# A change to a kernel

A Trainium2 kernel in raw Bass. Each change is traced through the code before it is run; then its result is given, and at the end why.

## The inputs

From the reference program:

~~~python
kernel_name = 'mk_adj_resnorm_d2_adj_r2_fa58e3'
~~~

The reference program's inputs, by name, type and shape:

~~~text
x: float32 [128, 128, 128]
adj: float32 [128, 128]
L0_gnn_Wg0: float32 [128, 128]
L0_gnn_bg0: float32 [128]
L0_gnn_Wg1: float32 [128, 128]
L0_gnn_bg1: float32 [128]
L0_gnn_Wih: float32 [4, 512, 128]
L0_gnn_Whh: float32 [4, 512, 128]
L0_gnn_bih: float32 [4, 512]
L0_gnn_bhh: float32 [4, 512]
L1_gnn_W1: float32 [256, 128]
L1_gnn_b1: float32 [256]
L1_gnn_g1: float32 [256]
L1_gnn_be1: float32 [256]
L1_gnn_W2: float32 [128, 256]
L1_gnn_b2: float32 [128]
L1_gnn_g2: float32 [128]
L1_gnn_be2: float32 [128]
~~~

## The kernel

This version passes the check below. Parts that the changes do not touch are left out, as marked.

~~~python
import math
from contextlib import ExitStack
import numpy as np
import concourse.bass as bass
from concourse import mybir
F32 = mybir.dt.float32
F16 = mybir.dt.float16
F32R = mybir.dt.float32r
ALU = mybir.AluOpType
ACT = mybir.ActivationFunctionType
P = 128
BANK = 512
EPS = 1e-5
GB = 8
SKIPS = (2, 3, 4)
W_SCALE = 2.0 ** 6
A_SCALE = 2.0 ** 4
H_SCALE = 2.0 ** 14
GATES_FIRST = ("i", "g", "o")
GATES_NEXT = ("i", "g", "f", "o")
GATE_AT = {"i": 0, "f": 1, "g": 2, "o": 3}
LSTM_JOBS = [("lstm", 1, c) for c in range(2)] + [("lstm", p, k) for p in SKIPS for k in range(p)]
def gates_of(job):
    return GATES_FIRST if job[1] == 1 or job[2] == 0 else GATES_NEXT
def columns_of(job):
    return BANK if job[1] == 1 else GB * (P // job[1])
def matmul_us(columns, passes):
    return passes * (columns / 2.4 + 2.5) / 1e3
ROUNDED_US = 0.235
MIX_US = 2 * matmul_us(2 * P + 7, 1)
WIDE_US = 2 * matmul_us(2 * BANK, 1)
def vector_us(columns, rate=1):
    return (77 + columns / rate) / 960 - 0.01
def scalar_us(columns, pointers):
    return (51 + 93 * pointers + columns / 1.2) / 1e3
FRONT_PAIRED = 3
BACK_WIDE = 2
LAST_APART = True
def front_stage(paired=False):
    ops, bank_free = [], None
    for stage, parts, before in (("mix0", 4, None), ("lin0", 1, "mix0"), ("lin1", 4, "lin0"), ("mix1", 4, "lin1")):
# ... lines 42 to 57 left out
BANK_OF = {"i": 0, "g": 1, "f": 2, "o": 0}
def bank_of(job, gate):
    return 2 if gate == "o" and gates_of(job) == GATES_FIRST else BANK_OF[gate]
def bank_reader(job, gate):
    return [n for n in gates_of(job) if bank_of(job, n) == BANK_OF[gate]][-1]
# ... lines 63 to 121 left out
        after = ("back", "mixed_low", min(n, 1)) if wide else ("back", "z_stats", n - 1) if n else ("back", "mixed_low", 1)
# ... lines 123 to 141 left out
def count_signals():
    total, at = {}, {}
    for _, op, _, _ in front_stage() + lstm_stage() + back_stage():
        name = signal_of(op)
        if name:
            total[name] = total.get(name, 0) + 1
            at[op] = total[name]
    return total, at
EARLIER = {
# ... lines 151 to 160 left out
SIGNAL_US = {"PE": {"ACT": 0.21, "DVE": 0.2, "PE": 4.0}, "ACT": {"PE": 0.29, "DVE": 0.16},
             "DVE": {"PE": 0.18, "DVE": 0.13, "ACT": 0.13, "POOL": 0.16}, "POOL": {"DVE": 0.2}}
AHEAD = {("DVE", "odd"): 0.1, ("DVE", "even"): 0.1, ("DVE", "front"): 0.3, ("DVE", "back"): -0.15,
         ("ACT", "back"): 0.4}
AHEAD_KIND = {("ACT", "mix0", "out"): 0.75, ("ACT", "lin0", "out"): -0.05, ("ACT", "lstm", 3): 0.05,
              ("ACT", "back", "z_stored"): -0.15, ("DVE", "back", "residual"): 0.1, ("DVE", "back", "stats"): 0.05}
AHEAD_LAST = {("back", 3): 0.15, ("front", 1): 0.1, ("back", 1): -0.2, ("front", 0): -0.05, ("odd", 0): -0.05}
AHEAD_OP = {
# ... lines 169 to 280 left out
def ahead(engine, stream, op, from_last):
    kind = op[0][0:2] if isinstance(op[0], tuple) else op[0:2]
    return (AHEAD_OP.get((engine, stream, op), 0) + AHEAD.get((engine, stream), 0) + AHEAD_KIND.get((engine, *kind), 0)
            + AHEAD_LAST.get((stream, from_last), 0))
# ... lines 285 to 293 left out
    at = dict.fromkeys(queue, 0)
# ... lines 295 to 319 left out
def cut_order(halves):
    order = plan_order(halves)
    cuts = [t for t, q, op in order["PE"] if op == ("mix0", "product", 0, 0) and q % 2 == 0]
    chunks = {e: [[(q - 2 * k, op) for t, q, op in ops
                   if (k == 0 or t >= cuts[k]) and (k + 1 == len(cuts) or t < cuts[k + 1])]
                  for k in range(len(cuts))] for e, ops in order.items()}
    runs = [(k0, k1) for k0 in range(1, len(cuts)) for k1 in range(k0 + 1, len(cuts))
            if all(c[k] == c[k0] for c in chunks.values() for k in range(k0, k1))
            and all(q + 2 * k0 >= by for c in chunks.values() for q, op in c[k0] for by, _ in EARLIER.get(op, ()))]
    return chunks, max(runs, key=lambda r: r[1] - r[0])
def gnn_lstm_kernel(nc, x, adj, adjT, w0, b0_rep, w1, b1_rep, wih1, b_ih, b_hh, wr, gw1, gw2, vec1, vec2, out):
    HALVES = x.shape[0]
    GROUPS = HALVES // 2
    HW = GB * P
    CHUNKS = HALVES * 2
    PER, AT = count_signals()
    CHUNK_OF, (LOOP_FROM, LOOP_TO) = cut_order(HALVES)
    x1_dram = nc.dram_tensor("x1_kept", [HALVES, P, HW], F32, kind="Internal").ap()
    with ExitStack() as ctx:
        def sb(name, shape, dt=F32):
            return ctx.enter_context(nc.sbuf_tensor(name, shape, dt))
        def sem(name):
            return ctx.enter_context(nc.semaphore(name))
# ... lines 343 to 345 left out
        ident = sb("ident", [P, P])
# ... lines 347 to 362 left out
        small = sb("small", [P, 16])
# ... lines 364 to 366 left out
        x_front = sb("x_front", [P, 2, BANK])
        mixed = sb("mixed", [P, 2, BANK])
        h0T_at = nc.sbuf_base
        h0T = sb("h0T", [P, 2, BANK])
        h1_lo = nc.alloc_sbuf_tensor_at("h1_lo", [P, 2, BANK], F32R, offset=h0T_at)
        h1_hi = sb("h1_hi", [P, 2, BANK], F32R)
        def two(name, shape, dt=F32):
            return [sb(f"{name}{h}", shape, dt) for h in range(2)]
        h_hi = two("h_hi", [P, P, GB], F16)
        h_lo = two("h_lo", [P, P, GB], F16)
        s_hi = two("s_hi", [P, BANK], F16)
        s_lo = two("s_lo", [P, BANK], F16)
        acts = {n: two(f"gate_{n}", [P, BANK]) for n in "igfo"}
        cell = two("cell", [P, BANK])
        rows_sb = sb("rows_sb", [P, 2, BANK])
        normed_sb = sb("normed_sb", [P, 2, BANK])
        rows = rows_sb
        normed = normed_sb
        scaled = [mixed, h0T, x_front, rows_sb]
        shapes = (("bn", (GB, 6)), ("comb", (3, GB)), ("veps", (GB,)), ("rstd", (GB,)), ("mean_rstd", (GB,)))
        terms = {name: [sb(name, [P, *shape])[:]] for name, shape in shapes}
        for u in range(1, 4):
            at = 96 * (u - 1)
            for name, shape in shapes:
                size = math.prod(shape)
                t = acts["i"][0][:, at:at + size]
                terms[name].append(t.rearrange("p (a n) -> p a n", a=shape[0]) if len(shape) > 1 else t)
                at += size
        bn, comb, veps, rstd, mean_rstd = (terms[name] for name, _ in shapes)
# ... lines 396 to 399 left out
        gate_bank = [[ctx.enter_context(nc.psum_tensor(f"gate_bank{h}{n}", [P, BANK], F32)) for n in range(3)]
                     for h in range(2)]
        front_bank = ctx.enter_context(nc.psum_tensor("front_bank", [P, BANK], F32))
        back_bank = ctx.enter_context(nc.psum_tensor("back_bank", [P, BANK], F32))
        setup_bank = gate_bank[1][2]
        row_bank = [gate_bank[0][0:2], gate_bank[1][0:2], [gate_bank[0][2], gate_bank[1][2]],
                    [front_bank, back_bank]]
# ... lines 407 to 425 left out
        S = {name: [sem(f"{name}{h}") for h in range(2)] if name in lstm_signals else sem(name) for name in PER}
# ... lines 427 to 441 left out
        r_ready = sem("r_ready")
        r_split = sem("r_split")
        r_high = sem("r_high")
        w2_ready = sem("w2_ready")
        z2_full = [sem(f"z2_full{m}") for m in range(4)]
        z2_kept = [sem(f"z2_kept{m}") for m in range(4)]
        z2_early = sem("early_z2_moments")
        sem_bn2 = sem("bn2_step")
        sem_bn2_pow = sem("bn2_pow")
        y_scaled = [[sem(f"y_scaled{n}{u}") for u in range(4)] for n in range(2)]
        x1_back = sem("x1_back")
        x1_back_end = sem("x1_back_end")
        bn2_mean = sem("bn2_mean")
        y_full = [sem(f"y_full{u}") for u in range(4)]
        y_mom = [sem(f"y_moments{u}") for u in range(4)]
        y_rstd = [sem(f"y_rstd{u}") for u in range(4)]
        y_norm = [sem(f"y_normed{u}") for u in range(4)]
        y_last = sem("y_last_normed")
        y_here = sem("y_normed_by_vector")
        y_out = sem("y_stored")
        y_shift = [sem(f"y_shift{u}") for u in range(4)]
        def signal(ins, op, h):
            name = signal_of(op)
            ins.then_inc(S[name][h] if name in lstm_signals else S[name], 1)
        def wait(eng, op, g, h):
            name = signal_of(op)
            if name in lstm_signals:
                eng.wait_ge(S[name][h], g * PER[name] + AT[op])
            else:
                eng.wait_ge(S[name], g * (2 * PER[name]) + (h * PER[name] + AT[op]))
        def wait_earlier(eng, op, g, h, by):
            h_then = (h - by) % 2
            g_then = g + (h - by) // 2 if (h - by) // 2 else g
            if not (isinstance(g_then, int) and g_then < 0):
                wait(eng, op, g_then, h_then)
        def loads(g, h, extra=0):
            return g * 32 + (16 * h + 16 + extra)
        def run(eng, engine, emit):
            def chunk(k, at):
                for q, op in CHUNK_OF[engine][at]:
                    emit(op, k + q // 2 if q // 2 else k, q % 2)
            for k in range(LOOP_FROM):
                chunk(k, k)
            with eng.Fori(LOOP_FROM, LOOP_TO) as k:
                chunk(k, LOOP_FROM)
            for k in range(LOOP_TO, len(CHUNK_OF[engine])):
                chunk(k, k)
        def paired(g, h):
            return isinstance(g, int) and 2 * g + h < FRONT_PAIRED
        def wide(g, h):
            return isinstance(g, int) and 2 * g + h >= HALVES - BACK_WIDE
        def agg(n):
            both = rows[:, n, :].bitcast(F16)
            return both[:, 0:BANK], both[:, BANK:2 * BANK]
        def front_to(g, h, n):
            return back_bank if paired(g, h) and n == 1 else front_bank
        def back_to(g, h, n):
            return gate_bank[0][n - 1] if wide(g, h) and n else back_bank
# ... lines 500 to 502 left out
        TURN = 8
        FIRST_SPLIT, SPLIT = (7,), (2, 6, 7)
        FIRST_RELUS, RELU_ORDER = (0, 1, 2, 3, 4, 7, 5, 6), (2, 0, 1, 6, 3, 4, 7, 5)
        def split_parts(c, k, j):
            return 2 * k + j + 1 if isinstance(c, int) and c == 0 else (
                c * (2 * len(SPLIT)) + (2 * k + j + 1 - 2 * (len(SPLIT) - len(FIRST_SPLIT))))
        def turn_order(c):
            return (FIRST_SPLIT, FIRST_RELUS) if isinstance(c, int) and c == 0 else (SPLIT, RELU_ORDER)
        w2_hi, w2_lo = (acts["g"][0][:].bitcast(F16)[:, 2 * P * n:2 * P * (n + 1)].rearrange("p (j n) -> p j n", j=2)
                        for n in range(2))
        r_parts = [t[:].bitcast(F16) for t in (x_front, mixed, rows_sb)]
        z2_bank = [gate_bank[0][0], gate_bank[1][0], gate_bank[0][2], gate_bank[1][2]]
        LAST = HALVES // 4 - 1
        free_at_start = [z2_kept, y_full, y_norm]
        FIRST_LOADS, LOADS = 4, 8
        STAY_WARM = 20
        WARM_UP = 8
        block = ctx.enter_context(nc.Block())
        def scale_z2(eng, n, t, u):
            eng.wait_ge(y_full[u], 2 * t + 1)
            eng.tensor_scalar(scaled[u][:, n, :],
                              z[:, bass.ds(8 * t + (2 * u + n), 1), 0, :].rearrange("p o n -> p (o n)"),
                              small[:, 1:2], small[:, 2:3], ALU.mult, ALU.add).then_inc(y_scaled[n][u], 1)
        def flat(t):
            return t.rearrange("p a n -> p (a n)")
        def last_z_bank(n):
            return last_bank[(0, 2, 1, 3)[n]]
        def half_of(dram, g, h):
            if isinstance(g, int):
                return dram[2 * g + h]
            return dram[bass.ds(2 * g + h, 1)].rearrange("o p n -> p (o n)")
        def x1_at(g, h):
            return z[:, bass.ds(4 * g + 2 * h, 2), 1, :]
        @block.sync
        def _(sp):
            sp.dma_start(x_front[:, 0, :], x[0][:, 0:BANK]).then_inc(sem_x_first, 16)
            sp.dma_start(x_front[:, 1, :], x[0][:, BANK:2 * BANK]).then_inc(sem_x, 16)
            for dst, src in ((adj_sb[:], adj), (w0_sb[:], w0), (bias0[:], b0_rep),
                             (w1_sb[:], w1)):
# ... lines 542 to 547 left out
            def next_front(g, h):
                wait(sp, ("mix0", "product", 1, 3), g, h)
                g_next, h_next = (g, 1) if h == 0 else (g + 1, 0)
                sp.dma_start(flat(x_front[:]), half_of(x, g_next, h_next)).then_inc(sem_x, 16)
            def back(g, h, more=True):
                wait(sp, ("back", "normed", 1), g, h)
                sp.dma_start(half_of(x1_dram, g, h), flat(normed[:])).then_inc(sem_kept, 16)
                if more:
                    wait(sp, ("back", "z", 3), g, h)
                    g_next, h_next = (g, 1) if h == 0 else (g + 1, 0)
                    sp.dma_start(flat(rows[:]), half_of(x, g_next, h_next)).then_inc(sem_xb, 16)
# ... lines 559 to 570 left out
            sp.wait_ge(last_normed, 2)
            sp.dma_start(x1_dram[HALVES - 1], flat(normed[:])).then_inc(sem_kept, 16)
            sp.wait_ge(sem_kept, 16 * HALVES)
            def fetch_x1(g, h, signal):
                for c in range(2):
                    sp.wait_ge(z2_full[2 * h + c], g + 1)
                sp.dma_start(x1_at(g, h), half_of(x1_dram, g, h).rearrange("p (a n) -> p a n", a=2)
                             ).then_inc(signal, 16)
# ... lines 579 to 583 left out
            def store(t, u):
                g, h = 2 * t + u // 2, u % 2
                sp.wait_ge(y_norm[u], t + 2)
                sp.dma_start(half_of(out, g, h).rearrange("p (a n) -> p a n", a=2), x1_at(g, h)).then_inc(y_out, 16)
            with sp.Fori(0, LAST) as t:
# ... lines 589 to 594 left out
            for n in range(2):
                if n == 0:
                    sp.wait_ge(y_last, 1)
                else:
                    sp.wait_ge(y_here, 2)
                sp.dma_start(out[HALVES - 1][:, n * BANK:(n + 1) * BANK], z[:, CHUNKS - 2 + n, 1, :]
                             ).then_inc(y_out, 16)
            sp.wait_ge(y_out, 16 * (HALVES + 1))
        @block.gpsimd
        def _(pool):
            for pair in free_at_start:
                for s in pair:
                    pool.sem_inc(s, 1)
            nc.gpsimd.memset(ident[:], 0.0).then_inc(sem_ident, 1)
            nc.gpsimd.memset(neg_half[:], -0.5).then_inc(sem_ident, 1)
            pool.wait_ge(sem_ident, 2)
            nc.gpsimd.affine_select(out=ident[:], in_=ident[:], compare_op=ALU.not_equal, fill=1.0, base=0,
                                    pattern=[[-1, P]], channel_multiplier=1).then_inc(sem_ident, 1)
            pool.wait_ge(sem_degree, 4)
            nc.gpsimd.tensor_tensor(small[:, 3:4], small[:, 2:3], neg_half[:, 0:1], ALU.pow).then_inc(sem_setup_pool, 1)
            def emit(op, g, h):
                wait(pool, ("back", "moments", 2), g, h)
                signal(nc.gpsimd.tensor_tensor(rstd[0][:], veps[0][:], neg_half[:], ALU.pow), op, h)
            run(pool, "POOL", emit)
            for n in range(2):
                at = slice(4 * n, 4 * n + 4)
                pool.wait_ge(last_moments, 4 * n + 4)
                nc.gpsimd.tensor_tensor(rstd[0][:, at], veps[0][:, at], neg_half[:, at], ALU.pow).then_inc(last_rstd, 1)
            pool.wait_ge(sem_bn1, 2)
            nc.gpsimd.tensor_tensor(small[:, 6:8], small[:, 4:6], neg_half[:, 0:2], ALU.pow).then_inc(sem_bn1_pow, 1)
            for c in range(CHUNKS // TURN):
                split, relus = turn_order(c)
                for k, m in enumerate(split):
                    parts = r_parts[SPLIT.index(m)]
                    pool.wait_ge(r_ready, c * (2 * TURN) + (2 * relus.index(m) + 2))
                    if c > 1 or (c and m in FIRST_SPLIT):
                        pool.wait_ge(z2_full[m % 4], (c - 1) * (TURN // 4) + (m // 4 + 1))
                    for j in range(2):
                        nc.gpsimd.tensor_copy(parts[:, j, 0:BANK], z[:, c * TURN + m, j, :]).then_inc(r_high, 1)
                    for j in range(2):
                        pool.wait_ge(r_high, split_parts(c, k, j))
                        nc.gpsimd.tensor_tensor(parts[:, j, BANK:2 * BANK], z[:, c * TURN + m, j, :],
                                                parts[:, j, 0:BANK], ALU.subtract).then_inc(r_split, 1)
            pool.wait_ge(sem_bn2, 2)
            nc.gpsimd.tensor_tensor(small[:, 13:14], small[:, 12:13], neg_half[:, 0:1], ALU.pow).then_inc(sem_bn2_pow, 1)
            pool.wait_ge(sem_bn2, 3)
            for u in range(4):
                scale_z2(pool, 1, 0, u)
            def row_powers(t, u, at=slice(0, GB), seen=0):
                first_twice = 1 if u == 0 and not seen and not (isinstance(t, int) and t == 0) else 0
                done = t + 1 + first_twice + seen
                pool.wait_ge(y_mom[u], 4 * done)
                nc.gpsimd.tensor_tensor(rstd[u][:, at], veps[u][:, at], neg_half[:, at], ALU.pow).then_inc(y_rstd[u], 1)
                pool.wait_ge(y_rstd[u], done)
                nc.gpsimd.tensor_tensor(mean_rstd[u][:, at], comb[u][:, 2, at], rstd[u][:, at], ALU.mult
                                        ).then_inc(y_shift[u], 1)
            for u in range(4):
                if u == 0:
                    row_powers(0, 0, slice(0, 4))
                    row_powers(0, 0, slice(4, 8), 1)
                else:
                    row_powers(0, u)
                scale_z2(pool, 1, 1, u)
            for t in range(1, LAST + 1):
                for u in range(4):
                    if t < LAST:
                        pool.wait_ge(y_mom[u], 4 * (t + 1 + (u == 0)))
                        scale_z2(pool, 1, t + 1, u)
                    row_powers(t, u)
        def window(t, p, k):
            nw = P // p
            return t[:, k:k + p * (nw - 1) + 1:p, :]
        def by_node(t):
            return t.rearrange("p (w b) -> p w b", b=GB)
        @block.tensor
        def _(pe):
            mm = nc.tensor.matmul
            def keep_warm(bank, count):
                for _ in range(count):
                    mm(bank[:], s_hi[0][:, 0:P], s_hi[0][:], start=True, stop=True)
# ... lines 675 to 677 left out
            def emit(op, g, h):
                if op == ("lin0", "product", 0, 0) and isinstance(g, int) and (g, h) == (0, 0):
                    pe.wait_ge(sem_first, 16 * FIRST_LOADS)
                    mm(setup_bank[:, 0:P], bias0[:], adjT_sb[:], start=True, stop=True).then_inc(sem_setup_pe, 1)
                if isinstance(op[0], tuple):
                    lstm_product(op, g, h)
# ... lines 684 to 792 left out
                def high_part(dst, w, v, start):
                    mm(dst, w[0], v[0], start=start, stop=False)
                    mm(dst, w[1], v[0], start=False, stop=False)
# ... lines 796 to 835 left out
            for n in range(4):
# ... lines 837 to 840 left out
                mm(last_z_bank(n)[:], gw1_lo[:, n % 2, :], high, start=False, stop=False)
                mm(last_z_bank(n)[:], gw1_hi[:, n % 2, :], low, start=False, stop=True).then_inc(last_z, 1)
            keep_warm(warm_bank, STAY_WARM)
            pe.wait_ge(w2_ready, 3)
            def z2_turn(c):
                split, relus = turn_order(c)
                for m in range(TURN):
                    to = z2_bank[m % 4][:]
                    pe.wait_ge(z2_kept[m % 4], c * (TURN // 4) + (m // 4 + 1))
                    if m in split:
                        parts = r_parts[SPLIT.index(m)]
# ... lines 852 to 857 left out
                    else:
                        for j in range(2):
                            pe.wait_ge(r_ready, c * (2 * TURN) + (2 * relus.index(m) + j + 1))
                            last = mm(to, gw2_sb[:, j, :],
                                      z[:, bass.ds(c * TURN + m, 1), j, :].rearrange("p o n -> p (o n)"),
                                      start=(j == 0), stop=(j == 1))
                    last.then_inc(z2_full[m % 4], 1)
            z2_turn(0)
            with pe.Fori(1, CHUNKS // TURN) as c:
                z2_turn(c)
            def x1_rows(t, u, n, first):
                return mm(row_bank[u][n][:], ident[:],
                          z[:, bass.ds(8 * t + (2 * u + n), 1), 1, :].rearrange("p o n -> p (o n)"),
                          start=first, stop=not first, skip_group_check=True)
            def rows_out(t, u, x1_there=()):
                pe.wait_ge(y_norm[u], t + 1)
                for n in range(2):
                    to = row_bank[u][n]
                    pe.wait_ge(y_scaled[n][u], t + 1)
                    for b in range(4):
                        at = slice(b * P, (b + 1) * P)
                        if n in x1_there:
                            last = mm(to[:, at], scaled[u][:, n, at], ident[:], start=False, stop=(b == 3),
                                      skip_group_check=True)
                        else:
                            mm(to[:, at], scaled[u][:, n, at], ident[:],
                               start=(b == 0), stop=False, is_transpose=True, skip_group_check=True)
                    if n not in x1_there:
                        last = x1_rows(t, u, n, False)
                    last.then_inc(y_full[u], 1)
            pe.wait_ge(x1_back, 16 * (HALVES - 2))
            for u in range(2):
                pe.wait_ge(z2_kept[u], CHUNKS // 4 + 1)
            for u, n in ((0, 0), (0, 1), (1, 0)):
                x1_rows(0, u, n, True)
            for m in range(2, 4):
                pe.wait_ge(z2_kept[m], CHUNKS // 4 + 1)
            for u in range(4):
                rows_out(0, u, ((0, 1), (0,), (), ())[u])
            pe.wait_ge(x1_back_end, 32)
            with pe.Fori(1, HALVES // 4) as t:
                for u in range(4):
                    rows_out(t, u)
        @block.scalar
        def _(act):
            activation = nc.scalar.activation
            act.dma_start(adjT_sb[:], adjT).then_inc(sem_adjT, 16)
            act.wait_ge(sem_zeros, 1)
            activation(small[:, 0:1], s_hi[0][:, 0:1], ACT.Sigmoid)
            def weights_high(s):
                activation(w_hi[:, s], w_stage[:, s], ACT.Copy, scale=W_SCALE).then_inc(sem_high, 1)
            def first_weights():
                act.wait_ge(sem_wr, 16)
                weights_high(0)
            def other_weights():
                weights_high(1)
                weights_high(2)
                activation(gw1_hi[:], gw1_stage, ACT.Copy, scale=W_SCALE).then_inc(sem_high, 1)
            first_pair = {(0, ("mix1", "out", 1)): first_weights, (1, ("lin0", "out", 1)): other_weights}
            def emit(op, g, h):
                emit_one(op, g, h)
                if isinstance(g, int) and g == 0 and (h, op) in first_pair:
                    first_pair[h, op]()
# ... lines 921 to 969 left out
            for n in range(4):
                act.wait_ge(last_z_stats, n + 1)
                activation(z[:, CHUNKS - 2 + n // 2, n % 2, :], last_z_bank(n)[:], ACT.Identity,
                           bias=v1_sb[:, 0, n % 2:n % 2 + 1], scale=1.0 / (W_SCALE * A_SCALE)).then_inc(last_z_stored, 1)
            act.wait_ge(last_z_stored, 4)
            act.wait_ge(sem_loaded, 16 * LOADS)
            act.wait_ge(sem_bn1, 3)
            def relus(c):
                for m in turn_order(c)[1]:
                    for j in range(2):
                        at = z[:, bass.ds(c * TURN + m, 1), j, :].rearrange("p o n -> p (o n)")
                        activation(at, at, ACT.Relu, bias=small[:, 10 + j:11 + j], scale=small[:, 8 + j:9 + j]
                                   ).then_inc(r_ready, 1)
            relus(0)
            with act.Fori(1, CHUNKS // TURN) as c:
                relus(c)
            def normed_rows(t, u, sets=range(2)):
                for n in sets:
                    for b in range(4):
                        at = z[:, bass.ds(8 * t + (2 * u + n), 1), 1, b * P:(b + 1) * P]
                        ins = activation(at.rearrange("p o n -> p (o n)"), row_bank[u][n][:, b * P:(b + 1) * P],
                                         ACT.Identity, bias=mean_rstd[u][:, 4 * n + b:4 * n + b + 1],
                                         scale=rstd[u][:, 4 * n + b:4 * n + b + 1])
                return ins
            act.wait_ge(sem_bn2, 3)
            for t, u in ((0, 1), (0, 2), (0, 3), (1, 0)):
                act.wait_ge(y_full[u], 2 * t + 1)
                activation(scaled[u][:, 0, :], z[:, 8 * t + 2 * u, 0, :], ACT.Identity, bias=small[:, 2:3],
                           scale=small[:, 1:2]).then_inc(y_scaled[0][u], 1)
            for n in range(2):
                act.wait_ge(y_shift[0], n + 1)
                ins = normed_rows(0, 0, (n,))
            ins.then_inc(y_norm[0], 1)
            for u in range(1, 4):
                act.wait_ge(y_shift[u], 1)
                normed_rows(0, u).then_inc(y_norm[u], 1)
            with act.Fori(1, LAST) as t:
                for u in range(4):
                    act.wait_ge(y_shift[u], t + 1 + (u == 0))
                    normed_rows(t, u).then_inc(y_norm[u], 1)
            for u in range(4):
                act.wait_ge(y_shift[u], LAST + 1 + (u == 0))
                normed_rows(LAST, u, range(2) if u < 2 else range(1)).then_inc(y_last if u == 3 else y_norm[u], 1)
        @block.vector
        def _(dve):
            ve = nc.vector
            ve.memset(s_hi[0][:], 0.0).then_inc(sem_zeros, 1)
            dve.wait_ge(sem_adjT, 16)
            dve.wait_ge(sem_first, 16 * FIRST_LOADS)
            dve.wait_ge(sem_ident, 3)
            scratch = normed_sb
            ve.tensor_copy(ident16[:], ident[:])
            ve.tensor_tensor(scratch[:, 0, 0:P], adj_sb[:], ident[:], ALU.mult)
            ve.tensor_tensor(scratch[:, 0, P:2 * P], adj_sb[:], adjT_sb[:], ALU.add)
            ve.tensor_tensor(adj_sb[:], adj_sb[:], ident[:], ALU.add).then_inc(sem_degree, 1)
            dve.wait_ge(sem_degree, 1)
            ve.tensor_tensor(scratch[:, 1, 0:P], scratch[:, 0, P:2 * P], scratch[:, 0, 0:P], ALU.subtract
                             ).then_inc(sem_degree, 1)
            dve.wait_ge(sem_degree, 2)
            ve.reduce_sum(small[:, 1:2], scratch[:, 1, 0:P], mybir.AxisListType.X).then_inc(sem_degree, 1)
            dve.wait_ge(sem_degree, 3)
            ve.tensor_scalar_add(small[:, 2:3], small[:, 1:2], 1.0).then_inc(sem_degree, 1)
            dve.wait_ge(sem_setup_pe, 1)
            ve.tensor_copy(bias0[:], setup_bank[:, 0:P]).then_inc(sem_degree, 1)
            dve.wait_ge(sem_degree, 5)
            def over4(t):
                return t[:].unsqueeze(1).broadcast_to([P, 4, P])
            def split_input_weights():
                dve.wait_ge(sem_loaded, 16 * LOADS)
                ve.tensor_copy(wih1_hi[:], wih1_stage).then_inc(sem_wih, 1)
                dve.wait_ge(sem_wih, 1)
                ve.tensor_tensor(wih1_lo[:], wih1_stage, wih1_hi[:].bitcast(F32), ALU.subtract).then_inc(sem_wih, 1)
                ve.tensor_tensor(lstm_bias[:], lstm_bias[:], bhh_sb[:], ALU.add).then_inc(sem_setup, 1)
                dve.wait_ge(sem_setup_pool, 1)
                ve.tensor_scalar(normed_sb[:, 1, P:2 * P], ident[:], small[:, 3:4], None, ALU.mult).then_inc(sem_setup, 1)
            def split_weights(s):
                if s == 0:
                    dve.wait_ge(sem_wr, 16)
                dve.wait_ge(sem_high, s + 1)
                for m in range(2):
                    last = ve.scalar_tensor_tensor(out=w_lo[:, s, m, :], in0=w_stage[:, s, m, :], scalar=W_SCALE,
                                                   in1=w_hi[:, s, m, :], op0=ALU.mult, op1=ALU.subtract)
                last.then_inc(sem_split, 1)
            def prepare_back():
                dve.wait_ge(sem_high, 4)
                ve.scalar_tensor_tensor(out=gw1_lo[:], in0=gw1_stage, scalar=W_SCALE, in1=gw1_hi[:], op0=ALU.mult,
                                        op1=ALU.subtract).then_inc(sem_split, 1)
            def scale_ahat():
                dve.wait_ge(sem_setup_pe, 2)
                ve.tensor_scalar(ahatT[:], setup_bank[:, 0:P], small[:, 3:4], A_SCALE, ALU.mult, ALU.mult).then_inc(sem_ahat, 1)
            first_half = {
                ("lin0", "biased", 1): split_input_weights,
# ... lines 1062 to 1067 left out
            def emit(op, g, h):
# ... lines 1069 to 1088 left out
                if isinstance(g, int) and (g, h) == (0, 0) and op in first_half:
                    first_half[op]()
            def row_stats(t, bn_t, n):
                for b in range(4):
                    last = ve.bn_stats(bn_t[:, 4 * n + b, :], t[:, b * P:(b + 1) * P])
                return last
            def row_moments(bn_t, comb_t, veps_t, step):
                mean_e, m2_e, mean_o, m2_o = (bn_t[:, :, n] for n in (1, 2, 4, 5))
                apart, m2, mean = (comb_t[:, n, :] for n in range(3))
# ... lines 1098 to 1107 left out
            def normalize(src, dst, comb_t, rstd_t, n):
                for b in range(4 * n, 4 * n + 4):
                    at = slice(b * P, (b + 1) * P)
                    last = ve.tensor_scalar(flat(dst[:])[:, at], flat(src[:])[:, at], comb_t[:, 2, b:b + 1],
                                            rstd_t[:, b:b + 1], ALU.subtract, ALU.mult)
                return last
            def back_rows(op, g, h):
# ... lines 1115 to 1136 left out
                elif what == "mixed_low":
                    wait(dve, ("back", "mixed", n), g, h)
                    high, low = agg(n)
                    ins = ve.tensor_tensor(low, back_to(g, h, n)[:], high, ALU.subtract)
# ... lines 1141 to 1182 left out
            def early_aggregate(j):
                ve.bn_aggr(mv[:, j, :], z_moments[:, j, 0:CHUNKS - 2, :].rearrange("p c s -> p (c s)")
                           ).then_inc(early_moments, 1)
            wait(dve, ("back", "z_stats", 3), GROUPS - 1, 0)
            dve.wait_ge(sem_x, 16 * HALVES)
            for n in range(2):
                at = slice(4 * n, 4 * n + 4)
                dve.wait_ge(last_tokens, n + 1)
                ve.scalar_tensor_tensor(out=rows[:, n, :], in0=last_mix_bank[n][:], scalar=1.0 / H_SCALE,
                                        in1=x_front[:, n, :], op0=ALU.mult, op1=ALU.add).then_inc(last_residual, 1)
                dve.wait_ge(last_residual, n + 1)
                row_stats(rows[:, n, :], bn[0], n).then_inc(last_moments, 1)
                for step in range(3):
                    dve.wait_ge(last_moments, 4 * n + step + 1)
                    row_moments(bn[0][:, at, :], comb[0][:, :, at], veps[0][:, at], step).then_inc(last_moments, 1)
            dve.wait_ge(sem_kept, 16 * (HALVES - 1))
            for n in range(2):
                dve.wait_ge(last_rstd, n + 1)
                normalize(rows, normed, comb[0], rstd[0], n).then_inc(last_normed, 1)
            for n in range(2):
                early_aggregate(n)
# ... lines 1204 to 1211 left out
            for n in range(4):
                dve.wait_ge(last_z, n + 1)
                ve.bn_stats(z_moments[:, n % 2, CHUNKS - 2 + n // 2, :], last_z_bank(n)[:]).then_inc(last_z_stats, 1)
            dve.wait_ge(early_moments, 3)
            dve.wait_ge(last_z_stats, 4)
            for j in range(2):
                last = ve.bn_aggr(mv[:, j, :], z_moments[:, j, :, :].rearrange("p c s -> p (c s)")[:, 6 * (CHUNKS - 2) - 3:])
            last.then_inc(sem_bn1, 1)
            dve.wait_ge(sem_bn1, 1)
            scale = 1.0 / (W_SCALE * A_SCALE)
            ve.tensor_scalar(small[:, 4:6], mv[:, 0:2, 1], scale ** 2, EPS, ALU.mult, ALU.add).then_inc(sem_bn1, 1)
            ve.scalar_tensor_tensor(out=small[:, 14:16], in0=mv[:, 0:2, 0], scalar=-scale, in1=v1_sb[:, 0, :],
                                    op0=ALU.mult, op1=ALU.subtract).then_inc(bn1_mean, 1)
            dve.wait_ge(bn1_mean, 1)
            ve.tensor_tensor(small[:, 12:14], small[:, 14:16], v1_sb[:, 1, :], ALU.mult).then_inc(bn1_mean, 1)
            dve.wait_ge(bn1_mean, 2)
            dve.wait_ge(sem_bn1_pow, 1)
            ve.tensor_tensor(small[:, 8:10], small[:, 6:8], v1_sb[:, 1, :], ALU.mult)
            for j in range(2):
                last = ve.scalar_tensor_tensor(out=small[:, 10 + j:11 + j], in0=small[:, 12 + j:13 + j],
                                               scalar=small[:, 6 + j:7 + j], in1=v1_sb[:, 2, j:j + 1],
                                               op0=ALU.mult, op1=ALU.add)
            last.then_inc(sem_bn1, 1)
            ve.tensor_scalar(gw2_sb[:], gw2_sb[:], W_SCALE, None, ALU.mult).then_inc(w2_ready, 1)
            dve.wait_ge(w2_ready, 1)
            ve.tensor_copy(w2_hi, gw2_sb[:]).then_inc(w2_ready, 1)
            dve.wait_ge(w2_ready, 2)
            ve.tensor_tensor(w2_lo, gw2_sb[:], w2_hi, ALU.subtract).then_inc(w2_ready, 1)
            def z2_stats(c, m):
                dve.wait_ge(z2_full[m], c + 1)
                return ve.bn_stats(z_moments[:, 0, bass.ds(4 * c + m, 1), :].rearrange("p o s -> p (o s)"), z2_bank[m][:])
            def keep_z2(c, m):
                ve.tensor_scalar(z[:, bass.ds(4 * c + m, 1), 0, :].rearrange("p o n -> p (o n)"),
                                 z2_bank[m][:], 1.0 / W_SCALE, v2_sb[:, 0:1], ALU.mult, ALU.add).then_inc(z2_kept[m], 1)
            def z2_triples(c):
                return z_moments[:, 0, :, :].rearrange("p c s -> p (c s)")[:, max(6 * c - 3, 0):]
            def early_z2(c0, c1, turn):
                dve.wait_ge(z2_early, 3 * turn + 1)
                ve.bn_aggr(mv[:, 0, :], z2_triples(c0)[:, 0:6 * (c1 - c0) + (3 if c0 else 0)]).then_inc(z2_early, 1)
                dve.wait_ge(z2_early, 3 * turn + 2)
                ve.memset(z_moments[:, 0, c1 - 1, 3:4], float(BANK * c1))
                ve.tensor_copy(z_moments[:, 0, c1 - 1, 4:5], mv[:, 0, 0:1])
                ve.tensor_scalar(z_moments[:, 0, c1 - 1, 5:6], mv[:, 0, 1:2], float(BANK * c1), None, ALU.mult
                                 ).then_inc(z2_early, 1)
            QUARTERS = CHUNKS // 4
# ... lines 1257 to 1277 left out
            dve.wait_ge(z2_early, 7)
            ve.bn_aggr(mv[:, 0, :], z2_triples(CHUNKS - 4)).then_inc(sem_bn2, 1)
            dve.wait_ge(sem_bn2, 1)
            ve.tensor_scalar(small[:, 12:13], mv[:, 0, 1:2], 1.0 / W_SCALE ** 2, EPS, ALU.mult, ALU.add
                             ).then_inc(sem_bn2, 1)
            ve.scalar_tensor_tensor(out=small[:, 14:15], in0=mv[:, 0, 0:1], scalar=-1.0 / W_SCALE, in1=v2_sb[:, 0:1],
                                    op0=ALU.mult, op1=ALU.subtract).then_inc(bn2_mean, 1)
            dve.wait_ge(bn2_mean, 1)
            ve.tensor_tensor(small[:, 15:16], small[:, 14:15], v2_sb[:, 1:2], ALU.mult).then_inc(bn2_mean, 1)
            keep_z2(QUARTERS - 1, 3)
            dve.wait_ge(bn2_mean, 2)
            dve.wait_ge(sem_bn2_pow, 1)
            ve.tensor_tensor(small[:, 1:2], small[:, 13:14], v2_sb[:, 1:2], ALU.mult)
            ve.scalar_tensor_tensor(out=small[:, 2:3], in0=small[:, 15:16], scalar=small[:, 13:14], in1=v2_sb[:, 2:3],
                                    op0=ALU.mult, op1=ALU.add).then_inc(sem_bn2, 1)
            def row_steps(bn_t, comb_t, veps_t, step):
                mean_e, m2_e, mean_o, m2_o = (bn_t[:, :, n] for n in (1, 2, 4, 5))
                apart, m2, minus_mean = (comb_t[:, n, :] for n in range(3))
                if step == 0:
                    ve.scalar_tensor_tensor(out=m2, in0=m2_e, scalar=P * EPS, in1=m2_o, op0=ALU.add, op1=ALU.add)
                    return ve.tensor_tensor(apart, mean_e, mean_o, ALU.subtract)
                if step == 1:
                    ve.scalar_tensor_tensor(out=minus_mean, in0=apart, scalar=-0.5, in1=mean_o, op0=ALU.mult,
                                            op1=ALU.subtract)
                    return ve.scalar_tensor_tensor(out=veps_t, in0=apart, scalar=0.25, in1=apart, op0=ALU.mult,
                                                   op1=ALU.mult)
                return ve.scalar_tensor_tensor(out=veps_t, in0=m2, scalar=1.0 / P, in1=veps_t, op0=ALU.mult,
                                               op1=ALU.add)
            def row_terms(t, u, scaled_next, sets=range(2), seen=0):
                first_twice = 1 if u == 0 and not seen and not (isinstance(t, int) and t == 0) else 0
                at = slice(4 * sets[0], 4 * sets[-1] + 4)
                for n in sets:
                    dve.wait_ge(y_full[u], 2 * t + n + 2)
                    last = row_stats(row_bank[u][n], bn[u], n)
                last.then_inc(y_mom[u], 1)
                for step in range(3):
                    dve.wait_ge(y_mom[u], 4 * (t + first_twice + seen) + step + 1)
                    row_steps(bn[u][:, at, :], comb[u][:, :, at], veps[u][:, at], step).then_inc(y_mom[u], 1)
                    if step == 1 and scaled_next:
                        scale_z2(dve, 0, *scaled_next)
            dve.wait_ge(sem_bn2, 3)
            scale_z2(dve, 0, 0, 0)
            row_terms(0, 0, None, (0,))
            row_terms(0, 0, None, (1,), 1)
            for u in range(1, 4):
                row_terms(0, u, (1, u))
            with dve.Fori(1, LAST) as t:
                for u in range(4):
                    row_terms(t, u, (t + 1, u))
            for u in range(4):
                row_terms(LAST, u, None)
            for u in range(2, 4):
                dve.wait_ge(y_shift[u], LAST + 1)
                for b in range(4):
                    last = ve.tensor_scalar(z[:, 8 * LAST + 2 * u + 1, 1, b * P:(b + 1) * P],
                                            row_bank[u][1][:, b * P:(b + 1) * P], rstd[u][:, 4 + b:5 + b],
                                            mean_rstd[u][:, 4 + b:5 + b], ALU.mult, ALU.add)
                last.then_inc(y_here, 1)
        return nc
INPUTS = ("x", "adj", "adjT", "w0", "b0_rep", "w1", "b1_rep", "wih1", "b_ih", "b_hh", "wr", "gw1", "gw2",
          "vec1", "vec2")
def kernel(**inputs):
# ... lines 1340 to 1364 left out
    for name in INPUTS:
        arrays[f"in_{name}"] = np.ascontiguousarray(laid[name])
        args.append(nc.dram_tensor(f"in_{name}", arrays[f"in_{name}"].shape, F32, kind="ExternalInput").ap())
    out = nc.dram_tensor("out", (nb // GB, P, GB * P), F32, kind="ExternalOutput").ap()
# ... lines 1369 to 1372 left out
~~~

## The check

Each version is built for the chip and then run in the instruction-level simulator with its race detector on. The run must end, and the outputs must be finite and agree with the reference within bounds. A version can fail by a data race, a semaphore race, a deadlock, NaN or inf, wrong values, a read of memory that it has not written, or a refusal by the build. The simulator fills memory that was never written with NaN and refuses most reads of bytes that still belong to an earlier tile. The race detector takes semaphore waits and drains, with what follows from them, as order. Queue order serves between TensorE's matmuls and transposes, except in the row-tile case below; on another engine it does not order a compute instruction's write after an earlier compute instruction's read, whatever the distance. It also counts as data races, when nothing orders them, two engines on one PSUM bank and 32-partition quadrant, reads included; two matmuls from different row tiles of one tiling mode into one bank and quadrant; and two Pool instructions in which different Q7 cores both read or both write the same 16 partitions, the cores being counted from each operand's start partition. A wait on an engine's compute instruction covers its earlier compute instructions. Most reads of SBUF or PSUM bytes last written under another tensor's name are refused, padding included.

## Change 1, to the kernel above

~~~diff
--- before.py
+++ after.py
@@ -382,7 +382,7 @@
         normed_sb = sb("normed_sb", [P, 2, BANK])
         rows = rows_sb
         normed = normed_sb
-        scaled = [mixed, h0T, x_front, rows_sb]
+        scale_diag, shift_diag, ones = (h0T[:, 0, n * P:(n + 1) * P] for n in range(3))
         shapes = (("bn", (GB, 6)), ("comb", (3, GB)), ("veps", (GB,)), ("rstd", (GB,)), ("mean_rstd", (GB,)))
         terms = {name: [sb(name, [P, *shape])[:]] for name, shape in shapes}
         for u in range(1, 4):
@@ -448,7 +448,7 @@
         z2_early = sem("early_z2_moments")
         sem_bn2 = sem("bn2_step")
         sem_bn2_pow = sem("bn2_pow")
-        y_scaled = [[sem(f"y_scaled{n}{u}") for u in range(4)] for n in range(2)]
+        z2_terms = sem("z2_terms_ready")
         x1_back = sem("x1_back")
         x1_back_end = sem("x1_back_end")
         bn2_mean = sem("bn2_mean")
@@ -513,16 +513,11 @@
         r_parts = [t[:].bitcast(F16) for t in (x_front, mixed, rows_sb)]
         z2_bank = [gate_bank[0][0], gate_bank[1][0], gate_bank[0][2], gate_bank[1][2]]
         LAST = HALVES // 4 - 1
-        free_at_start = [z2_kept, y_full, y_norm]
+        free_at_start = [z2_kept, y_norm]
         FIRST_LOADS, LOADS = 4, 8
         STAY_WARM = 20
         WARM_UP = 8
         block = ctx.enter_context(nc.Block())
-        def scale_z2(eng, n, t, u):
-            eng.wait_ge(y_full[u], 2 * t + 1)
-            eng.tensor_scalar(scaled[u][:, n, :],
-                              z[:, bass.ds(8 * t + (2 * u + n), 1), 0, :].rearrange("p o n -> p (o n)"),
-                              small[:, 1:2], small[:, 2:3], ALU.mult, ALU.add).then_inc(y_scaled[n][u], 1)
         def flat(t):
             return t.rearrange("p a n -> p (a n)")
         def last_z_bank(n):
@@ -637,9 +632,6 @@
                                                 parts[:, j, 0:BANK], ALU.subtract).then_inc(r_split, 1)
             pool.wait_ge(sem_bn2, 2)
             nc.gpsimd.tensor_tensor(small[:, 13:14], small[:, 12:13], neg_half[:, 0:1], ALU.pow).then_inc(sem_bn2_pow, 1)
-            pool.wait_ge(sem_bn2, 3)
-            for u in range(4):
-                scale_z2(pool, 1, 0, u)
             def row_powers(t, u, at=slice(0, GB), seen=0):
                 first_twice = 1 if u == 0 and not seen and not (isinstance(t, int) and t == 0) else 0
                 done = t + 1 + first_twice + seen
@@ -648,18 +640,12 @@
                 pool.wait_ge(y_rstd[u], done)
                 nc.gpsimd.tensor_tensor(mean_rstd[u][:, at], comb[u][:, 2, at], rstd[u][:, at], ALU.mult
                                         ).then_inc(y_shift[u], 1)
-            for u in range(4):
-                if u == 0:
-                    row_powers(0, 0, slice(0, 4))
-                    row_powers(0, 0, slice(4, 8), 1)
-                else:
-                    row_powers(0, u)
-                scale_z2(pool, 1, 1, u)
+            row_powers(0, 0, slice(0, 4))
+            row_powers(0, 0, slice(4, 8), 1)
+            for u in range(1, 4):
+                row_powers(0, u)
             for t in range(1, LAST + 1):
                 for u in range(4):
-                    if t < LAST:
-                        pool.wait_ge(y_mom[u], 4 * (t + 1 + (u == 0)))
-                        scale_z2(pool, 1, t + 1, u)
                     row_powers(t, u)
         def window(t, p, k):
             nw = P // p
@@ -869,21 +855,24 @@
                 return mm(row_bank[u][n][:], ident[:],
                           z[:, bass.ds(8 * t + (2 * u + n), 1), 1, :].rearrange("p o n -> p (o n)"),
                           start=first, stop=not first, skip_group_check=True)
+            def shift_in(to, stop=False):
+                for b in range(4):
+                    last = mm(to[:, b * P:(b + 1) * P], ones, shift_diag, start=False, stop=stop and b == 3,
+                              skip_group_check=True)
+                return last
+            def z2_rows(t, u, n, b, stop):
+                at = slice(b * P, (b + 1) * P)
+                return mm(row_bank[u][n][:, at],
+                          z[:, 8 * t + 2 * u + n, 0, at], scale_diag,
+                          start=False, stop=stop, skip_group_check=True)
             def rows_out(t, u, x1_there=()):
                 pe.wait_ge(y_norm[u], t + 1)
                 for n in range(2):
-                    to = row_bank[u][n]
-                    pe.wait_ge(y_scaled[n][u], t + 1)
+                    if n not in x1_there:
+                        x1_rows(t, u, n, True)
+                    shift_in(row_bank[u][n])
                     for b in range(4):
-                        at = slice(b * P, (b + 1) * P)
-                        if n in x1_there:
-                            last = mm(to[:, at], scaled[u][:, n, at], ident[:], start=False, stop=(b == 3),
-                                      skip_group_check=True)
-                        else:
-                            mm(to[:, at], scaled[u][:, n, at], ident[:],
-                               start=(b == 0), stop=False, is_transpose=True, skip_group_check=True)
-                    if n not in x1_there:
-                        last = x1_rows(t, u, n, False)
+                        last = z2_rows(t, u, n, b, b == 3)
                     last.then_inc(y_full[u], 1)
             pe.wait_ge(x1_back, 16 * (HALVES - 2))
             for u in range(2):
@@ -892,10 +881,20 @@
                 x1_rows(0, u, n, True)
             for m in range(2, 4):
                 pe.wait_ge(z2_kept[m], CHUNKS // 4 + 1)
-            for u in range(4):
-                rows_out(0, u, ((0, 1), (0,), (), ())[u])
+            pe.wait_ge(z2_terms, 2)
+            for b in range(4):
+                z2_rows(0, 0, 0, b, False)
+            pe.wait_ge(z2_terms, 3)
+            for n in range(2):
+                if n:
+                    for b in range(4):
+                        z2_rows(0, 0, n, b, False)
+                shift_in(row_bank[0][n], True).then_inc(y_full[0], 1)
+            rows_out(0, 1, (0,))
+            for u in range(2, 4):
+                rows_out(0, u)
             pe.wait_ge(x1_back_end, 32)
-            with pe.Fori(1, HALVES // 4) as t:
+            for t in range(1, HALVES // 4):
                 for u in range(4):
                     rows_out(t, u)
         @block.scalar
@@ -983,22 +982,16 @@
             relus(0)
             with act.Fori(1, CHUNKS // TURN) as c:
                 relus(c)
-            def normed_rows(t, u, sets=range(2)):
-                for n in sets:
-                    for b in range(4):
-                        at = z[:, bass.ds(8 * t + (2 * u + n), 1), 1, b * P:(b + 1) * P]
-                        ins = activation(at.rearrange("p o n -> p (o n)"), row_bank[u][n][:, b * P:(b + 1) * P],
-                                         ACT.Identity, bias=mean_rstd[u][:, 4 * n + b:4 * n + b + 1],
-                                         scale=rstd[u][:, 4 * n + b:4 * n + b + 1])
+            def normed_rows(t, u, first=0, count=GB):
+                for k in range(first, first + count):
+                    n, b = k // 4, k % 4
+                    at = z[:, bass.ds(8 * t + (2 * u + n), 1), 1, b * P:(b + 1) * P]
+                    ins = activation(at.rearrange("p o n -> p (o n)"), row_bank[u][n][:, b * P:(b + 1) * P],
+                                     ACT.Identity, bias=mean_rstd[u][:, k:k + 1], scale=rstd[u][:, k:k + 1])
                 return ins
-            act.wait_ge(sem_bn2, 3)
-            for t, u in ((0, 1), (0, 2), (0, 3), (1, 0)):
-                act.wait_ge(y_full[u], 2 * t + 1)
-                activation(scaled[u][:, 0, :], z[:, 8 * t + 2 * u, 0, :], ACT.Identity, bias=small[:, 2:3],
-                           scale=small[:, 1:2]).then_inc(y_scaled[0][u], 1)
             for n in range(2):
                 act.wait_ge(y_shift[0], n + 1)
-                ins = normed_rows(0, 0, (n,))
+                ins = normed_rows(0, 0, 4 * n, 4)
             ins.then_inc(y_norm[0], 1)
             for u in range(1, 4):
                 act.wait_ge(y_shift[u], 1)
@@ -1009,7 +1002,7 @@
                     normed_rows(t, u).then_inc(y_norm[u], 1)
             for u in range(4):
                 act.wait_ge(y_shift[u], LAST + 1 + (u == 0))
-                normed_rows(LAST, u, range(2) if u < 2 else range(1)).then_inc(y_last if u == 3 else y_norm[u], 1)
+                normed_rows(LAST, u, 0, GB if u < 2 else 4).then_inc(y_last if u == 3 else y_norm[u], 1)
         @block.vector
         def _(dve):
             ve = nc.vector
@@ -1232,6 +1225,7 @@
                                                scalar=small[:, 6 + j:7 + j], in1=v1_sb[:, 2, j:j + 1],
                                                op0=ALU.mult, op1=ALU.add)
             last.then_inc(sem_bn1, 1)
+            ve.memset(ones, 1.0).then_inc(z2_terms, 1)
             ve.tensor_scalar(gw2_sb[:], gw2_sb[:], W_SCALE, None, ALU.mult).then_inc(w2_ready, 1)
             dve.wait_ge(w2_ready, 1)
             ve.tensor_copy(w2_hi, gw2_sb[:]).then_inc(w2_ready, 1)
@@ -1303,29 +1297,30 @@
                                                    op1=ALU.mult)
                 return ve.scalar_tensor_tensor(out=veps_t, in0=m2, scalar=1.0 / P, in1=veps_t, op0=ALU.mult,
                                                op1=ALU.add)
-            def row_terms(t, u, scaled_next, sets=range(2), seen=0):
+            def row_terms(t, u, sets=range(2), seen=0, between=()):
                 first_twice = 1 if u == 0 and not seen and not (isinstance(t, int) and t == 0) else 0
                 at = slice(4 * sets[0], 4 * sets[-1] + 4)
                 for n in sets:
-                    dve.wait_ge(y_full[u], 2 * t + n + 2)
+                    dve.wait_ge(y_full[u], 2 * t + n + 1)
                     last = row_stats(row_bank[u][n], bn[u], n)
                 last.then_inc(y_mom[u], 1)
                 for step in range(3):
                     dve.wait_ge(y_mom[u], 4 * (t + first_twice + seen) + step + 1)
                     row_steps(bn[u][:, at, :], comb[u][:, :, at], veps[u][:, at], step).then_inc(y_mom[u], 1)
-                    if step == 1 and scaled_next:
-                        scale_z2(dve, 0, *scaled_next)
+                    if between:
+                        between[step]()
             dve.wait_ge(sem_bn2, 3)
-            scale_z2(dve, 0, 0, 0)
-            row_terms(0, 0, None, (0,))
-            row_terms(0, 0, None, (1,), 1)
+            for k, to in enumerate((scale_diag, shift_diag)):
+                ve.tensor_scalar(to, ident[:], small[:, 1 + k:2 + k], None, ALU.mult).then_inc(z2_terms, 1)
+            row_terms(0, 0, (0,))
+            row_terms(0, 0, (1,), 1)
             for u in range(1, 4):
-                row_terms(0, u, (1, u))
+                row_terms(0, u)
             with dve.Fori(1, LAST) as t:
                 for u in range(4):
-                    row_terms(t, u, (t + 1, u))
+                    row_terms(t, u)
             for u in range(4):
-                row_terms(LAST, u, None)
+                row_terms(LAST, u)
             for u in range(2, 4):
                 dve.wait_ge(y_shift[u], LAST + 1)
                 for b in range(4):
~~~

### Trace

1. The diff, hunk by hunk.
- `scaled` goes; `scale_diag`, `shift_diag`, `ones` become columns 0:128, 128:256, 256:384 of `h0T[:, 0]`, whose bytes also carry the name `h1_lo`.
- `y_scaled` is replaced by the semaphore `z2_terms`.
- `y_full` loses its starting increment; `scale_z2` is deleted.
- Pool loses `wait_ge(sem_bn2, 3)`, its `scale_z2` calls and an extra `y_mom` wait.
- PE gains `shift_in` and `z2_rows`; `rows_out` becomes x1, shift, z2; (0,0) is written out with `z2_terms` waits; `Fori` becomes a Python loop.
- ACT: `normed_rows` takes `first`, `count`; the four scaling activations and the `sem_bn2` wait go.
- DVE: `memset(ones, 1.0)`; two `tensor_scalar` build the diagonals; the `y_full` wait drops by one.

2. Arithmetic. A matmul gives `lhsT.T @ rhs`. `z2_rows` gives out[m, n] = sum_k z[k, m]·scale_diag[k, n] = z[n, m]·small[n, 1]. `shift_in` gives sum_k 1·shift_diag[k, n] = small[n, 2]. The sum is the transpose of z·small[:,1] + small[:,2], which `scale_z2` and the transposes produced. The values match the old formula.

3. Operands. All three views are F32 [128,128] in SBUF, and `z` slot 0 is indexed with Python integers once `Fori` is unrolled, so the stationary operand has a fixed address. Outputs are 128 fp32 columns of one bank. The DVE `tensor_scalar` has the same form as `tensor_scalar(normed_sb[...], ident[:], small[:, 3:4], None, ALU.mult)`: SBUF input, pointer scalar, both from partition 0. No allocation grows, and eight semaphores become one.

4. Accumulation bits. The Trainium skill, "PSUM — Partial Sum Buffer", states that a first matmul clears the bits of its bank and sets them on the columns it writes, and later ones add where bits are set. `x1_rows(t, u, n, True)` writes all 512 columns with `start=True`, so every later `start=False` adds. Banks (0,0), (0,1), (1,0) get it in the early loop; `rows_out(0, 1, (0,))` skips only n=0. Each bank is started exactly once per trip.

5. Who writes the new names? `ones` by the memset, `z2_terms` = 1; `scale_diag` makes 2, `shift_diag` 3, all on DVE in that order. PE waits `z2_terms, 2` before `z2_rows` and `z2_terms, 3` before the first `shift_in`. Each view is written as `h0T` before it is read, so the alias `h1_lo` causes no stale read. The memset's order after earlier readers of those bytes runs through `dve.wait_ge(last_z, n + 1)` for PE and `sem_bn1_pow`; which engines last touch `h0T` is in left-out lines.

6. `small[:, 1:3]`: `ve.tensor_tensor(small[:, 1:2], ...)` has no increment, but the next DVE instruction raises `sem_bn2` to 3, and `dve.wait_ge(sem_bn2, 3)` stands before the diagonals. A wait on an engine's compute instruction covers its earlier compute instructions, which settles the read.

7. `y_full` counts. From 0, trip t gives 2t+1 after n=0 and 2t+2 after n=1. DVE waits `2 * t + n + 1`: t=0 gives 1, 2; t=1 gives 3, 4; t=LAST gives 2·LAST+1, 2·LAST+2. For (0,0) the two `shift_in(..., True).then_inc(y_full[0], 1)` give 1 and 2. PE alone increments, so the waits are met by one increment each.

8. Bank reuse. `pe.wait_ge(y_norm[u], t + 1)` is 1 from the Pool start at t=0, then ACT's `normed_rows(t-1, u)`, itself behind `y_shift`, `y_mom` and DVE's `row_stats`. `row_bank[2]` is `z2_bank[2]`, `z2_bank[3]`, covered by `z2_kept[m], CHUNKS // 4 + 1`; `row_bank[0][0]` and `row_bank[1][0]` by the waits for u = 0, 1. At (0,0), DVE reads `gate_bank[0][0]` while PE writes `gate_bank[0][1]`: separate banks.

9. `z` slot 0 as PE operand. `keep_z2` writes chunk 4c+m and raises `z2_kept[m]`; PE has seen all four at their last count. Slot 1 is read only after `x1_back` and `x1_back_end`, and ACT overwrites chunk 8t+2u+n only behind `y_full` of the same trip. The ACT rewrite gives k = 4n+b, the same columns as before; `GB if u < 2 else 4` equals the old sets.

10. Removed waits on ACT and Pool. `act.wait_ge(sem_bn2, 3)` guarded only the deleted activations. Pool's `row_powers` keeps `pool.wait_ge(y_mom[u], 4 * done)`: done = 1, 2 at (0,0), 3 at (1,0), t+1 for u ≥ 1, matching DVE's four increments per call. Its write of `rstd[u]` at trip t follows `y_mom`, `y_full`, `y_norm[u] >= t+1`, hence ACT's reads of trip t-1.

11. Did a removed wait order DVE's own reuse of `bn`, `comb`, `veps`? `row_stats(t, u)` writes `bn[u]`, last read by steps 0 and 1 of trip t-1. The chain `y_full` ← `y_norm` ← `y_shift` ← `y_mom >= 4·done` covers step 2 of t-1. At (0,0) the two sets use columns 0:4 and 4:8, disjoint. For the second call, `y_mom[0]` goes 4 → 5 at `row_stats`, then waits 5, 6, 7; these lines are as before apart from the deleted `scale_z2(dve, ...)`. One question remains: step 2 of set 0 raises `y_mom[0]` to 4 and the next increment follows on the same engine after `dve.wait_ge(y_full[0], 2)`; Pool's wait for 4 is met by DVE's fourth increment in queue order, one source only.

12. Deadlock? DVE: `sem_bn2` 3, diagonals, then `y_full[0] >= 1`. PE: `z2_kept[3]` final comes from `keep_z2(QUARTERS - 1, 3)`, issued before the diagonals; `z2_terms` 2 and 3 need nothing from PE's row phase. The chain PE → DVE → Pool → ACT → PE advances each trip, and SP's `y_norm[u], t + 2`, `y_last`, `y_here` counts are untouched.

13. Neighbours of the memset. Before it stands the `sem_bn1` instruction on `small`; after it the `gw2_sb` scaling: other bytes. The diagonals overwrite `h0T[:, 0, 0:256]` long after the front stage, behind the `last_z` and `z2_full` waits; `r_parts` uses `x_front`, `mixed`, `rows_sb`, not `h0T`. PE at `x1_rows(0, u, n, True)` passes `stop=False`, and `skip_group_check=True` is on every new matmul.

14. Weighing. No printed line leaves an access unordered, counts agree on first, middle and last trips, and the arithmetic is equivalent in fp32. The riskiest new access is PE reading `ones` and `shift_diag` in bytes shared with `h1_lo`; DVE's writes under the name `h0T` and `pe.wait_ge(z2_terms, 3)` close it. The remaining doubt lies in left-out users of `h0T` before the memset. The forecast is a pass.

Verdict before the run: it passes the check (chance of passing: 85 in 100).

### Result

The version passed the check. It also gave the right result on a Trainium2 chip.

## Why change 1 passed

A near version failed with a data race:

~~~text
PsumBankConflict: PSUM bank conflict (core 0): DVE READ(gate_bank00) and the earlier PE WRITE(gate_bank00) both use PSUM bank 0, partitions 0-31, and nothing orders them: the earlier instruction is PE instruction #4181 and engine DVE is only synchronized with PE instructions through #4175.
Prior Instruction I-4292 :  PE Matmult wait:S[z2_terms_ready]>=3 out=[dt.float32@gate_bank00_set+384:[[512, 128], [1, 128]]] in=[dt.float32@h0T_set+128:[[1024, 128], [1, 128]], dt.float32@h0T_set+256:[[1024, 128], [1, 128]]] start_tensor_calc=False stop_tensor_calc=True tile_size=(128, 128) tile_position=(0, 0)  update:S[y_full0]++1
[cut]
~~~

From that version to this one (the hunks that bear on the fault; 2 others are left out):

~~~diff
--- before.py
+++ after.py
@@ -885,11 +885,10 @@
             for b in range(4):
                 z2_rows(0, 0, 0, b, False)
-                pe.wait_ge(z2_terms, 3)
-                mm(row_bank[0][0][:, b * P:(b + 1) * P], ones, shift_diag, start=False, stop=(b == 3),
-                   skip_group_check=True).then_inc(y_full[0], 1)
-            shift_in(row_bank[0][1])
-            for b in range(4):
-                last = z2_rows(0, 0, 1, b, b == 3)
-            last.then_inc(y_full[0], 1)
+            pe.wait_ge(z2_terms, 3)
+            for n in range(2):
+                if n:
+                    for b in range(4):
+                        z2_rows(0, 0, n, b, False)
+                shift_in(row_bank[0][n], True).then_inc(y_full[0], 1)
             rows_out(0, 1, (0,))
             for u in range(2, 4):
@@ -1303,11 +1302,6 @@
                 at = slice(4 * sets[0], 4 * sets[-1] + 4)
                 for n in sets:
-                    if isinstance(t, int) and (t, u, n) == (0, 0, 0):
-                        for b in range(4):
-                            dve.wait_ge(y_full[0], b + 1)
-                            last = ve.bn_stats(bn[0][:, b, :], row_bank[0][0][:, b * P:(b + 1) * P])
-                    else:
-                        dve.wait_ge(y_full[u], rows_full(t, u, n))
-                        last = row_stats(row_bank[u][n], bn[u], n)
+                    dve.wait_ge(y_full[u], 2 * t + n + 1)
+                    last = row_stats(row_bank[u][n], bn[u], n)
                 last.then_inc(y_mom[u], 1)
                 for step in range(3):
~~~

The weakest place is the hand-over of `row_bank[0][0]` (`gate_bank00`) from PE to DVE at t=0, u=0. Eight 128-column matmuls land there after `x1_rows`. `shift_in(row_bank[0][n], True).then_inc(y_full[0], 1)` puts the single increment on the bank's last matmul, and `dve.wait_ge(y_full[u], 2 * t + n + 1)` holds `row_stats` until then. PE then writes `gate_bank[0][1]`, another bank.

The near version incremented `y_full[0]` after each column block, and DVE ran `bn_stats` on block b after `dve.wait_ge(y_full[0], b + 1)`. The message names I-4292, which writes `gate_bank00_set+384` from `h0T_set+128` and `h0T_set+256`: the shift matmul of b=3. DVE was synchronized through #4175, six before #4181. At two matmuls a block that is b=0, so the reader is likely the b=0 `bn_stats`.

The rule is in the message and in the Trainium skill, "PSUM — Partial Sum Buffer": two engines on one bank and 32-partition quadrant collide even at disjoint columns, with an error status and possibly wrong reads. That page also states that matmuls complete in program order, so the last increment covers the bank. No chip run of the near version is shown. This version was right on a chip.

The trace in hindsight. The forecast was right. Steps 7 and 8 decided it: one `y_full` increment per finished bank, with DVE on `gate_bank[0][0]` while PE writes `gate_bank[0][1]`.

Step 9 is false in "Slot 1 is read only after `x1_back` and `x1_back_end`": all eight `x1_rows` of t=0 stand before `pe.wait_ge(x1_back_end, 32)`, behind `x1_back` alone, and `z2_turn` reads j=1 earlier still.

Steps 5 and 13 rested on left-out users of `h0T` and on the `z2_full` wait in `z2_stats`, whose calls are left out; the pass with the race detector on settles that doubt for the check. Step 14 ranked `ones` and `shift_diag` as riskiest; the near version broke at the bank hand-over.

To carry over. When a change reorders the matmuls that fill a PSUM bank in column blocks, check that the semaphore releasing the DVE or ACT reader is raised by the last matmul into that bank and quadrant, or by a later matmul. An increment per column block lets a reader that waits only for an earlier block's increment overlap PE's writes to the other columns, which is a bank conflict.
